# A change to a kernel

A Trainium2 kernel in raw Bass. Each change is traced through the code before it is run; then its result is given, and at the end why.

## The inputs

From the reference program:

~~~python
kernel_name = 'mk_macaron_d1_jaxref_r4_ead143'
_drawn_inputs = setup_inputs
def setup_inputs(seed: int=0):
    np.random.seed(seed)
    _w = jnp.asarray
    def _L0_attn_setup():
        import jax, jax.numpy as jnp
        import numpy as np
        B, T, D, H = (1, 1024, 256, 16)
        HD = D // H
        W_LOCAL = 64
        N_GLOBAL = 64
        key = jax.random.key(seed)
        ks = jax.random.split(key, 7)
        s = 0.02
        return {'hidden_states': jax.random.normal(ks[0], (B, T, D), dtype=jnp.float32), 'Wqkv': jax.random.normal(ks[1], (D, 3 * D), dtype=jnp.float32) * s, 'bqkv': jnp.zeros((3 * D,), dtype=jnp.float32), 'Wout': jax.random.normal(ks[2], (D, D), dtype=jnp.float32) * s, 'bout': jnp.zeros((D,), dtype=jnp.float32), 'Wg': jax.random.normal(ks[3], (D, 1), dtype=jnp.float32) * s, 'bg': jnp.zeros((1,), dtype=jnp.float32)}
    _L0_attn_in = _L0_attn_setup()
    def _L0_ffn_setup():
        import jax, jax.numpy as jnp
        import numpy as np
        import math
        EMBED_DIM = 256
        FFN_DIM = 1024
        N_EXPERTS = 8
        TOP_K = 2
        CAP_FACTOR = 1.25
        key = jax.random.key(seed)
        k0, k1, k2, k3 = jax.random.split(key, 4)
        B, S = (4, 512)
        x = jax.random.normal(k0, (B, S, EMBED_DIM), dtype=jnp.float32)
        Wr = jax.random.normal(k1, (EMBED_DIM, N_EXPERTS), dtype=jnp.float32) * 0.02
        W1 = jax.random.normal(k2, (N_EXPERTS, EMBED_DIM, FFN_DIM), dtype=jnp.float32) * 0.02
        W2 = jax.random.normal(k3, (N_EXPERTS, FFN_DIM, EMBED_DIM), dtype=jnp.float32) * 0.02
        return {'x': x, 'Wr': Wr, 'W1': W1, 'W2': W2}
    _L0_ffn_in = _L0_ffn_setup()
    _d = {'L0_attn_hidden_states': _L0_attn_in['hidden_states'], 'L0_attn_Wqkv': _L0_attn_in['Wqkv'], 'L0_attn_bqkv': _L0_attn_in['bqkv'], 'L0_attn_Wout': _L0_attn_in['Wout'], 'L0_attn_bout': _L0_attn_in['bout'], 'L0_attn_Wg': _L0_attn_in['Wg'], 'L0_attn_bg': _L0_attn_in['bg'], 'L0_ffn_Wr': _L0_ffn_in['Wr'], 'L0_ffn_W1': _L0_ffn_in['W1'], 'L0_ffn_W2': _L0_ffn_in['W2']}
    _x0 = _d['L0_attn_hidden_states']
    _d['L0_attn_hidden_states'] = jax.random.normal(jax.random.fold_in(jax.random.key(seed), 1), (4, 2048, 256), dtype=_x0.dtype)
    del _x0
    return _d
def setup_inputs(seed=0):
    import zlib
    import numpy as np
    out = dict(_drawn_inputs(seed))
    spreads = {'L0_attn_bqkv': (0.0, 0.1), 'L0_attn_bout': (0.0, 0.1)}
    factors = {'L0_attn_Wqkv': 6.934, 'L0_attn_Wg': 8.0}
    for name, (base, spread) in spreads.items():
        noise = np.random.default_rng([zlib.crc32(name.encode()), seed]).standard_normal(out[name].shape)
        drawn = base * np.exp(spread * noise) if base else spread * noise
        out[name] = jnp.asarray(drawn.astype(out[name].dtype))
    for name, factor in factors.items():
        out[name] = (out[name] * factor).astype(out[name].dtype)
    return out
~~~

## The kernel

This version passes the check below. Parts that the changes do not touch are left out, as marked.

~~~python
import concourse.bass as bass
from concourse import mybir
from contextlib import ExitStack
FP32, FP16, BF16, I32 = mybir.dt.float32, mybir.dt.float16, mybir.dt.bfloat16, mybir.dt.int32
ALU = mybir.AluOpType
ACT = mybir.ActivationFunctionType
AX = mybir.AxisListType
P = 128
BATCH, SEQ, D = 4, 2048, 256
TOK = BATCH * SEQ
HEADS, HD = 16, 16
PAIRS = HEADS // 2
WINDOW = 64
N_GLOBAL = 64
EXPERTS, FFN, TOP_K = 8, 1024, 2
CAP = -(-TOK * TOP_K * 5 // (4 * EXPERTS))
EPS = 1e-5
KD = D // P
KF = FFN // P
GROUP = 4
GTOK = GROUP * P
GROUPS = TOK // GTOK
SLOTS = 256
HALVES = SLOTS // P
TILES = (TOK * TOP_K + EXPERTS * (SLOTS - 1)) // SLOTS
FULL_TILES = TOK * TOP_K // SLOTS
# ... lines 27 to 36 left out
WORDS = 4
W_FFN = 32.0
# ... lines 39 to 43 left out
class Memory:
# ... lines 45 to 48 left out
    def sb(self, name, shape, dt=FP32):
        return self.ctx.enter_context(self.nc.sbuf_tensor(f"{self.phase}_{name}", shape, dt))
    def ps(self, name, shape=(P, 512), dt=FP32):
        return self.ctx.enter_context(self.nc.psum_tensor(f"{self.phase}_{name}", list(shape), dt))
    def sem(self, name):
        s = Memory.part.enter_context(self.nc.semaphore(f"{self.phase}_{name}"))
        self.semaphores.append(s)
        return s
    def lasting_sem(self, name):
        return self.ctx.enter_context(self.nc.semaphore(name))
class Chain:
    def __init__(self, eng, sem, base=0):
        self.eng, self.sem, self.base, self.n = eng, sem, base, 0
    def __call__(self, ins):
        self.n += 1
        ins.then_inc(self.sem, 1)
        self.eng.wait_ge(self.sem, self.base + self.n)
def constants(m):
    c = {}
    c["ident"] = m.sb("ident", [P, P])
# ... lines 69 to 78 left out
    c["in_use"] = m.sb("in_use", [1, TILES], I32)
    c["tail_of"] = m.sb("tail_of", [1, EXPERTS], I32)
    c["list_out"] = [m.lasting_sem(f"list_out{b}") for b in range(2)]
    for w in (1, 2):
        for name in (f"x_in{w}", f"added{w}"):
            c[name] = [[m.lasting_sem(f"{name}_{b}{h}") for h in range(HALVES)] for b in range(2)]
    c["w1"] = m.sb("w1", [P, EXPERTS, 2, KD * FFN], FP16)
# ... lines 86 to 102 left out
X_BUFS, XN_BUFS, W_BUFS, ROOT_BUFS = 4, 2, 3, 4
# ... lines 104 to 126 left out
def router_phase(nc, ctx, c, scratch, which, x_src, acc_d, weights, spent, cap=CAP):
# ... lines 128 to 130 left out
    two = range(2)
    x = [m.sb(f"x{b}", [P, GROUP, D]) for b in range(X_BUFS)]
    xn = [m.sb(f"xn{b}", [P, GROUP, D]) for b in range(XN_BUFS)]
    xnT = [m.sb(f"xnT{b}", [P, KD, GTOK]) for b in two]
    wr = m.sb("wr", [P, KD, EXPERTS])
    before = m.sb("before", [P, P], BF16)
# ... lines 137 to 158 left out
    psT = [m.ps(f"psT{k}") for k in range(KD)]
# ... lines 160 to 165 left out
    ordered, ORDER_LINKS = m.sem("ordered"), 3
    stats_ready, mean_ready, ve_ready, rstd_ready, shift_ready = (
        m.sem("stats_ready"), m.sem("mean_ready"), m.sem("ve_ready"), m.sem("rstd_ready"), m.sem("shift_ready"))
    xn_ready, turned, kept = m.sem("xn_ready"), m.sem("turned"), m.sem("kept")
# ... lines 170 to 225 left out
    with nc.Block() as block:
        @block.sync
        def _(sp):
# ... lines 229 to 243 left out
            def load_weights(n):
                w, e, parts = (weights["w1"], n // 2, KD) if n % 2 == 0 else (weights["w2"], n // 2, KF)
# ... lines 246 to 259 left out
            def fill_lists(name, done):
                for n in range(LIST_PAD // (P * SLOTS)):
                    sp.dma_start(scratch[name][n * P * SLOTS:(n + 1) * P * SLOTS, :].rearrange(
                        "(p s) e -> p s e", p=P), empty[:, :, :]).then_inc(done, 16)
                sp.dma_start(scratch[name][LIST_PAD:LIST_PAD + SLOTS, :].rearrange("(p s) e -> p s e", p=1),
                             empty[0:1, :, :]).then_inc(done, 16)
# ... lines 266 to 323 left out
        def _(pool):
# ... lines 325 to 344 left out
            for done in spent:
                pool.sem_clear(done)
# ... lines 347 to 372 left out
        def _(act):
            if not first_time:
# ... lines 375 to 378 left out
                act.activation(wout[:, 0, :, :], wout32[:, :, :], ACT.Copy, scale=W_ATT).then_inc(wout_hi, 1)
# ... lines 380 to 385 left out
            def normalise(g):
                b, n = g % XN_BUFS, g // XN_BUFS
                act.wait_ge(shift_ready, g + 1)
                if n > 0:
                    act.wait_ge(turned, g - XN_BUFS + 1)
                for j in range(GROUP):
                    ins = act.activation(xn[b][:, j, :], x[g % X_BUFS][:, j, :], ACT.Identity,
                                         scale=line[g % ROOT_BUFS][:, j, 0:1], bias=line[g % ROOT_BUFS][:, j, 1:2])
                ins.then_inc(xn_ready, 1)
            def keep(g):
                act.wait_ge(turned, g + 1)
# ... lines 397 to 401 left out
            def roots(g):
# ... lines 403 to 405 left out
                act.activation(root[g % 2][:, :], root[g % 2][:, :], ACT.Exp, scale=-0.5).then_inc(rstd_ready, 1)
# ... lines 407 to 409 left out
            def weights_high(n):
                act.wait_ge(w_in[n % W_BUFS], 16 * (n // W_BUFS) + 16)
                act.activation(w_parts[n % 2][:, n // 2, 0, :], w32[n % W_BUFS][:, :], ACT.Copy,
                               scale=W_FFN).then_inc(w_hi, 1)
# ... lines 414 to 428 left out
        def _(pe):
# ... lines 430 to 462 left out
            def turn(g):
# ... lines 464 to 468 left out
                for j in range(GROUP):
                    for k in range(KD):
                        ins = pe.transpose(psT[k][:, j * P:(j + 1) * P], xn[g % XN_BUFS][:, j, k * P:(k + 1) * P],
                                           c["ident"][:, :])
                ins.then_inc(turned, 1)
            def score(g):
# ... lines 475 to 479 left out
                for j in range(GROUP):
                    for k in range(KD):
                        ins = pe.matmul(psR[g % 2][:, j * EXPERTS:(j + 1) * EXPERTS],
                                        xnT[g % 2][:, k, j * P:(j + 1) * P],
                                        wr[:, k, :], start=(k == 0), stop=(k == KD - 1))
# ... lines 485 to 503 left out
            def copy_high(n):
# ... lines 505 to 507 left out
                for q in range(4):
                    ins = pe.matmul(psW[:, q, :], c["ident16"][:, :],
                                    w_parts[n % 2][:, n // 2, 0, q * FFN // 2:(q + 1) * FFN // 2], start=True, stop=True)
# ... lines 511 to 528 left out
        def _(dve):
            if not first_time:
                dve.wait_ge(wout_hi, 1)
                link = Chain(dve, bias_rows)
                link(dve.scalar_tensor_tensor(bout_lo[:, :], bout32[:, :], W_ATT, bout_hi[:, :],
                                              ALU.mult, ALU.subtract))
# ... lines 535 to 537 left out
                dve.scalar_tensor_tensor(wout[:, 1, :, :], wout32[:, :, :], W_ATT, wout[:, 0, :, :],
                                         ALU.mult, ALU.subtract).then_inc(wout_lo, 1)
# ... lines 540 to 543 left out
            def attention_low(g):
                dve.wait_ge(at_hi, g + 1)
                for k in range(KD):
                    ins = dve.tensor_tensor(atT[1][:, k, :], psA[k][:, :], atT[0][:, k, :], ALU.subtract)
# ... lines 548 to 556 left out
            def statistics(g):
# ... lines 558 to 566 left out
                dve.nop(nofuse=True)
# ... lines 568 to 584 left out
            def weights_low(n):
                dve.wait_ge(w_copied, n + 1)
                dve.scalar_tensor_tensor(w_parts[n % 2][:, n // 2, 1, :].rearrange("p (q n) -> p q n", q=4),
                                         w32[n % W_BUFS][:, :].rearrange("p (q n) -> p q n", q=4), W_FFN,
                                         psW[:, :, :], ALU.mult, ALU.subtract).then_inc(w_lo, 1)
            def choose(g):
# ... lines 591 to 594 left out
                for k in two:
# ... lines 596 to 598 left out
                    link(dve.tensor_tensor(below, of[:, :, :], wide(best[:, k, :]), ALU.subtract))
# ... lines 600 to 608 left out
                dve.tensor_tensor(ex[b][:, :, EXPERTS], best[:, 1, :], best[:, 0, :],
                                  ALU.subtract).then_inc(exp_in, 1)
# ... lines 611 to 660 left out
            link(dve.tensor_tensor(c["count"][:, :], run[:, :], c["base"][:, :], ALU.subtract))
# ... lines 662 to 664 left out
            link(dve.tensor_scalar(counts_i[:, :], count, float(SLOTS - 1), None, ALU.add))
            link(dve.tensor_scalar(counts_i[:, :], counts_i[:, :], SLOTS.bit_length() - 1, None,
# ... lines 667 to 669 left out
            link(dve.tensor_scalar(counts_i[:, :], counts_i[:, :], SLOTS.bit_length() - 1, None,
                                   ALU.arith_shift_right))
            link(dve.scalar_tensor_tensor(c["tail_of"][:, :], counts_i[:, :], float(SLOTS), c["base"][0:1, :],
# ... lines 673 to 681 left out
            link(dve.tensor_tensor(begin[:, :], tile[:, :], begin[:, :], ALU.subtract))
            link(dve.tensor_scalar(begin[:, :], begin[:, :], float(SLOTS), float(-LIST_PAD), ALU.mult, ALU.add))
# ... lines 684 to 688 left out
            link(dve.tensor_copy(c["in_use"][:, :], live[:, :]))
SEARCH_BITS = 31
SEARCH_LINKS = 5
def capacity_phase(nc, ctx, c, scratch, which, cap=CAP):
# ... lines 693 to 710 left out
    ps = m.ps("ps", [P, 512])
# ... lines 712 to 716 left out
    with nc.Block() as block:
        @block.gpsimd
        def _(pool):
            flag = pool.value_load(over_cap[0:1, 0:1], min_val=0, max_val=1)
            with pool.If(flag > 0):
# ... lines 722 to 736 left out
        def _(dve):
            flag = dve.value_load(over_cap[0:1, 0:1], min_val=0, max_val=1)
            with dve.If(flag > 0):
# ... lines 740 to 745 left out
                with dve.Fori(0, SEARCH_BITS) as i:
# ... lines 747 to 751 left out
                    t(dve.tensor_scalar(enough[:, :], ps[:, 0:1], float(cap), -1.0, ALU.is_ge, ALU.mult))
# ... lines 753 to 764 left out
                s(dve.tensor_scalar(room[:, :], ps[:, 0:1], -1.0, float(cap), ALU.mult, ALU.add))
                s(dve.tensor_tensor(room[:, :], room[:, :], ps[:, 1:2], ALU.subtract))
# ... lines 767 to 772 left out
        def _(pe):
            flag = pe.value_load(over_cap[0:1, 0:1], min_val=0, max_val=1)
            with pe.If(flag > 0):
                with pe.Fori(0, SEARCH_BITS) as i:
                    pe.wait_ge(rows_ready, i + 1)
                    pe.matmul(ps[:, 0:1], same[:, :], in_row[:, 0:1], start=True, stop=True).then_inc(sums_ready, 1)
                pe.wait_ge(rows_ready, SEARCH_BITS + 1)
                pe.matmul(ps[:, 0:1], same[:, :], in_row[:, 0:1], start=True, stop=True)
                pe.matmul(ps[:, 1:2], earlier[:, :], in_row[:, 1:2], start=True, stop=True).then_inc(sums_ready, 1)
        @block.sync
        def _(sp):
            flag = sp.value_load(over_cap[0:1, 0:1], min_val=0, max_val=1)
            with sp.If(flag > 0):
# ... lines 786 to 788 left out
                sp.wait_ge(entries_out, 16)
def ffn_phase(nc, ctx, c, scratch, which, x_src, acc_d):
    m = Memory(nc, ctx, f"ffn{which}")
    list_d = scratch[f"list{which}"]
    spare_rows = acc_d.shape[0] > TOK
    two = range(2)
    PAIRS_F = KF // 2
    wanted = [m.sb(f"wanted{b}", [P, HALVES, WORDS], I32) for b in two]
# ... lines 797 to 812 stand in the diff
    h_hi = [m.sem(f"h_hi{f}") for f in range(PAIRS_F)]
    h_lo = [m.sem(f"h_lo{f}") for f in range(PAIRS_F)]
    if not spare_rows:
        tail = m.sb("tail", [P, EXPERTS, HALVES, WORDS], I32)
        token = m.sb("token", [P, EXPERTS, HALVES])
        before = m.sb("before", [P, EXPERTS, HALVES])
        unused = m.sb("unused", [P, EXPERTS, HALVES])
        other = m.sb("other", [P, EXPERTS, HALVES])
        slot = m.sb("slot", [P, HALVES])
        number = m.sb("number", [P, SLOTS])
        under = [m.sb(f"under{b}", [P, HALVES, SLOTS], BF16) for b in two]
        one = m.sb("one", [P, 1], BF16)
        tail_in, tail_set, tail_out, counting = m.sem("tail_in"), m.sem("tail_set"), m.sem("tail_out"), m.sem("counting")
        under_ready, under_summed, tail_ready = m.sem("under_ready"), m.sem("under_summed"), m.sem("tail_ready")
    def tile_loop(eng, body, between=None):
        with eng.Fori(0, FULL_TILES // 2) as i:
            for b in two:
# ... lines 830 to 838 stand in the diff
        return list_d[bass.ds(first, SLOTS), :].rearrange("(h p) e -> p h e", p=P)
    def load_tails(eng, experts):
        for e in experts:
            eng.dma_start(tail[:, e, :, :], tail_rows(eng, e)).then_inc(tail_in, 16)
    def follows(n, by):
        return not isinstance(n, int) or n + by < TILES
    with nc.Block() as block:
        @block.sync
        def _(sp):
            def load_entries(dst, n, done):
                start = sp.value_load(c["start_of"][0:1, bass.ds(n, 1)], min_val=0, max_val=LIST_PAD)
                sp.dma_start(dst[:, :, :],
                             list_d[bass.ds(start, SLOTS), :].rearrange("(h p) e -> p h e", p=P)).then_inc(done, 16)
            def tile(n, i, b):
                if follows(n, 2):
                    sp.wait_ge(normal[b], i + 1)
                    load_entries(wanted[b], n + 2, wanted_in[b])
# ... lines 856 to 863 stand in the diff
                for e in range(EXPERTS):
                    sp.dma_start(tail_rows(sp, e), tail[:, e, :, :]).then_inc(tail_out, 16)
                sp.wait_ge(tail_out, 16 * EXPERTS)
            tile_loop(sp, tile)
        @block.gpsimd
# ... lines 869 to 875 stand in the diff
                        out=x[b][:, h, :], out_offset=None, in_=x_src[:, :],
                        in_offset=bass.IndirectOffsetOnAxis(ap=source[b][:, h:h + 1], axis=0)
                    ).then_inc(x_in[b][h], 16)
            def tile(n, i, b):
                if follows(n, 2):
                    gather(i + 1, b)
                pool.wait_ge(y_ready[b], i + 1)
                pool.wait_ge(entry_in[b], 16 * i + 16)
                for h in two:
                    pool.wait_ge(added[1 - b][h], 16 * (i + b))
                pool.nop(nofuse=True)
# ... lines 887 to 889 left out
                        out_offset=bass.IndirectOffsetOnAxis(ap=entry[b][:, h, 0:1], axis=0)
                    ).then_inc(added[b][h], 16)
                if isinstance(n, int):
                    landed(n)
            def landed(n):
                for t in (n - 1, n):
                    for h in two:
                        pool.wait_ge(added[t % 2][h], 16 * (t // 2 + 1))
                for t in range(n + 1, min(n + 3, TILES)):
                    for h in two:
                        pool.wait_ge(x_in[t % 2][h], 16 * (t // 2 + 1))
            if not spare_rows:
                pool.iota(slot[:, :], pattern=[[P, HALVES]], base=0, channel_multiplier=1,
                          allow_small_or_imprecise_dtypes=True).then_inc(tail_set, 1)
                pool.iota(number[:, :], pattern=[[1, SLOTS]], base=0, channel_multiplier=0,
                          allow_small_or_imprecise_dtypes=True).then_inc(tail_set, 1)
                pool.memset(one[:, :], 1.0).then_inc(tail_set, 1)
            for b in two:
                gather(0, b)
# ... lines 909 to 930 stand in the diff
                    for f in two:
                        col = (2 * f2 + f) * P
# ... lines 933 to 944 stand in the diff
                        if h == 0 and f % 2 == 0:
                            pe.wait_ge(h_hi[f // 2], n + 1)
                            pe.wait_ge(h_lo[f // 2], n + 1)
                        for wh, hh in terms:
                            ins = pe.matmul(psY[b][:, h * D:(h + 1) * D], hT[b][hh][:, f, h * P:(h + 1) * P],
                                            w2[:, wh, f * D:(f + 1) * D],
                                            start=(f == 0 and (wh, hh) == terms[0]),
                                            stop=(f == KF - 1 and (wh, hh) == terms[-1]))
                ins.then_inc(summed[b], 1)
            def count_under():
                pe.wait_ge(tail_set, 3)
                for e in range(EXPERTS):
                    pe.wait_ge(under_ready, e + 1)
                    for n in two:
                        for h in two:
                            ins = pe.matmul(psY[1][:, e * HALVES + n:e * HALVES + n + 1],
                                            under[e % 2][:, h, n * P:(n + 1) * P], one[:, :],
                                            start=(h == 0), stop=(h == 1))
                    ins.then_inc(under_summed, 1)
            def stir(times):
# ... lines 965 to 971 stand in the diff
            tile_loop(pe, tile)
        @block.scalar
        def _(act):
            if not spare_rows:
                load_tails(act, range(EXPERTS // 2, EXPERTS))
# ... lines 977 to 992 stand in the diff
                    act.activation(hT[b][0][:, 2 * f2:2 * f2 + 2, :].rearrange("p f n -> p (f n)"),
# ... lines 994 to 1001 stand in the diff
                    act.wait_ge(added[b][h], 16 * i)
                for h in two:
                    ins = act.activation(y[b][:, h, :], psY[b][:, h * D:(h + 1) * D], ACT.Copy,
                                         scale=entry[b][:, h, 1:2].bitcast(FP32))
# ... lines 1006 to 1012 stand in the diff
            def sources(i, b):
                dve.wait_ge(wanted_in[b], 16 * i + 16)
                for h in two:
                    dve.wait_ge(x_in[b][h], 16 * i)
# ... lines 1017 to 1026 stand in the diff
                    dve.scalar_tensor_tensor(
# ... lines 1028 to 1035 stand in the diff
                link = Chain(dve, counting)
                dve.wait_ge(tail_set, 3)
                dve.wait_ge(tail_in, 16 * EXPERTS)
                link(dve.tensor_copy(token[:, :, :], tail[:, :, :, 0]))
                link(dve.tensor_tensor(before[:, :, :], token[:, :, :],
                                       slot[:, :].unsqueeze(1).to_broadcast([P, EXPERTS, HALVES]), ALU.subtract))
                dve.tensor_scalar(unused[:, :, :], token[:, :, :], float(TOK), None, ALU.is_ge)
                for e in range(EXPERTS):
# ... lines 1044 to 1050 left out
                link(dve.tensor_tensor(other[:, :, :], psY[1][:, 0:EXPERTS * HALVES].rearrange(
                    "p (e h) -> p e h", e=EXPERTS), slot[:, :].unsqueeze(1).to_broadcast([P, EXPERTS, HALVES]), ALU.add))
                link(dve.tensor_tensor(other[:, :, :], other[:, :, :], token[:, :, :], ALU.subtract))
# ... lines 1054 to 1057 left out
            tokens_lo(0, 0)
# ... lines 1059 to 1061 left out
def qkv_phase(nc, ctx, c, scratch, weights, spent):
    m = Memory(nc, ctx, "qkv")
    two = range(2)
    NG = 3 * D + 1
    W_COLUMNS = ((0, D, W_ATT), (D, 2 * D, W_ATT * SCORE_SCALE), (2 * D, NG, W_ATT))
    x = [m.sb(f"x{b}", [P, GROUP, D]) for b in two]
    xn = [m.sb(f"xn{b}", [P, GROUP, D]) for b in two]
    xT = [[m.sb(f"xT{b}{h}", [P, KD, GTOK], FP16) for h in two] for b in two]
# ... lines 1070 to 1073 left out
    shift = [m.sb(f"shift{b}", [P, GROUP]) for b in two]
    w32 = m.sb("w32", [P, KD, NG])
    w = m.sb("w", [P, 2, KD, NG + 1], FP16)
    bias_qk = m.sb("bias_qk", [P, 4])
    bias_v = m.sb("bias_v", [P, D])
    bias_g = m.sb("bias_g", [P, 1])
    qk = [m.sb(f"qk{b}", [P, 4, 2, GTOK], FP16) for b in two]
    v32 = [m.sb(f"v32{b}", [P, GROUP, D]) for b in two]
    vrow = [m.sb(f"vrow{b}", [P, GROUP, VROW], FP16) for b in two]
    z = [m.sb(f"z{b}", [P, GROUP]) for b in two]
    gate = [m.sb(f"gate{b}", [P, GROUP, 2]) for b in two]
    psT = [m.ps(f"psT{k}") for k in range(KD)]
    psQ = [m.ps(f"psQ{k}") for k in two]
    psV = [m.ps(f"psV{k}") for k in range(GROUP)]
    def both(name):
        return [m.sem(f"{name}{b}") for b in two]
    stats_ready, mean_ready, z_ready, gate_there = (
        both("stats_ready"), both("mean_ready"), both("z_ready"), both("gate_there"))
    w_in, w_hi, w_lo, consts, chain = m.sem("w_in"), m.sem("w_hi"), m.sem("w_lo"), m.sem("consts"), m.sem("chain")
    x_in, ve_ready, rstd_ready, shift_ready, xn_ready = (
        both("x_in"), both("ve_ready"), both("rstd_ready"), both("shift_ready"), both("xn_ready"))
    turned, xT_hi, xT_lo = both("turned"), both("xT_hi"), both("xT_lo")
    qk_sum, qk_hi, qk_lo = both("qk_sum"), both("qk_hi"), both("qk_lo")
    qk_out, v_out, gate_out = both("qk_out"), both("v_out"), both("gate_out")
    v_sum, v_ready, v_hi, v_rows = both("v_sum"), both("v_ready"), both("v_hi"), both("v_rows")
    exp_ready, gate_ready = both("exp_ready"), both("gate_ready")
# ... lines 1100 to 1103 left out
    with nc.Block() as block:
        @block.sync
        def _(sp):
            sp.dma_start(w32[:, :, 0:3 * D], weights["wqkv"].rearrange("(k p) n -> p k n", p=P)).then_inc(w_in, 16)
            sp.dma_start(w32[:, :, 3 * D:NG], weights["wg"].rearrange("(k p) n -> p k n", p=P),
                         allow_slow_non_contiguous=True).then_inc(w_in, 16)
            sp.dma_start(bias_qk[:, :], weights["bqkv"][0:2 * D].rearrange("(c p) -> p c", p=P),
                         allow_slow_non_contiguous=True).then_inc(w_in, 16)
            sp.dma_start(bias_v[:, :], weights["bqkv"][2 * D:3 * D].partition_broadcast(P)).then_inc(w_in, 16)
# ... lines 1113 to 1117 left out
            def store(i, s):
# ... lines 1119 to 1121 left out
                for half in two:
                    rows = scratch["qs" if half == 0 else "ks"].rearrange("(r p h) t -> r p h t", h=2, p=P)
                    first = tok if half == 0 else padded
                    for r in range(KD):
# ... lines 1126 to 1145 left out
        def _(pool):
# ... lines 1147 to 1160 left out
            def split_values(i, s):
# ... lines 1162 to 1164 left out
                pool.nop(nofuse=True)
                for part in two:
                    for j in range(GROUP):
# ... lines 1168 to 1172 left out
                        else:
                            ins = pool.tensor_tensor(lo, v, hi, ALU.subtract)
# ... lines 1175 to 1178 left out
            def step(i, s):
                if group_exists(i, s + 2):
                    root(i, s + 2)
                if s == -1:
                    for done in spent:
                        pool.sem_clear(done)
# ... lines 1185 to 1188 left out
        def _(act):
            act.wait_ge(w_in, 80)
            for lo, hi, scale in W_COLUMNS:
                ins = act.activation(w[:, 0, :, lo:hi], w32[:, :, lo:hi], ACT.Copy, scale=scale)
            ins.then_inc(w_hi, 1)
            def normalise(i, s):
                i, b = group_turn(i, s)
                act.wait_ge(shift_ready[b], i + 1)
                act.wait_ge(turned[b], i)
                for j in range(GROUP):
                    ins = act.activation(xn[b][:, j, :], x[b][:, j, :], ACT.Identity,
                                         scale=rstd[b][:, j:j + 1], bias=shift[b][:, j:j + 1])
                ins.then_inc(xn_ready[b], 1)
            def high(i, s):
                i, b = group_turn(i, s)
                act.wait_ge(turned[b], i + 1)
                for k in range(KD):
                    ins = act.activation(xT[b][0][:, k, :], psT[k][:, :], ACT.Copy)
                ins.then_inc(xT_hi[b], 1)
            def queries_keys(i, s):
                i, b = group_turn(i, s)
                act.wait_ge(qk_out[b], 64 * i)
                for n in range(4):
                    act.wait_ge(qk_sum[n % 2], 4 * i + 2 * b + n // 2 + 1)
                    act.activation(qk[b][:, n, 0, :], psQ[n % 2][:, :], ACT.Identity,
                                   bias=bias_qk[:, n:n + 1]).then_inc(qk_hi[n % 2], 1)
            def gates(i, s):
                i, b = group_turn(i, s)
                act.wait_ge(v_ready[b], i + 1)
                for j in range(GROUP):
                    ins = act.activation(z[b][:, j:j + 1], psV[j][:, D:D + 1], ACT.Exp, scale=-1.0,
                                         bias=bias_g[:, :])
# ... lines 1221 to 1232 left out
        def _(pe):
            pe.wait_ge(w_lo, 1)
            terms = ((0, 0), (0, 1), (1, 0))
            def turn(i, s):
                i, b = group_turn(i, s)
                pe.wait_ge(xn_ready[b], i + 1)
                pe.wait_ge(xT_lo[1 - b], i + b)
                for j in range(GROUP):
                    for k in range(KD):
                        ins = pe.transpose(psT[k][:, j * P:(j + 1) * P], xn[b][:, j, k * P:(k + 1) * P],
                                           c["ident"][:, :])
                ins.then_inc(turned[b], 1)
            def queries_keys(i, s):
                i, b = group_turn(i, s)
                pe.wait_ge(xT_lo[b], i + 1)
                for n in range(4):
                    pe.wait_ge(qk_lo[n % 2], 4 * i + 2 * b + n // 2)
                    for k in range(KD):
                        for wh, xh in terms:
                            ins = pe.matmul(psQ[n % 2][:, :], w[:, wh, k, n * P:(n + 1) * P], xT[b][xh][:, k, :],
                                            start=(k == 0 and (wh, xh) == terms[0]),
                                            stop=(k == KD - 1 and (wh, xh) == terms[-1]))
                    ins.then_inc(qk_sum[n % 2], 1)
            def values(i, s):
                i, b = group_turn(i, s)
                pe.wait_ge(exp_ready[1 - b], i + b)
                for j in range(GROUP):
                    for k in range(KD):
                        for wh, xh in terms:
                            ins = pe.matmul(psV[j][:, 0:D + 1], xT[b][xh][:, k, j * P:(j + 1) * P],
                                            w[:, wh, k, 2 * D:NG],
                                            start=(k == 0 and (wh, xh) == terms[0]),
                                            stop=(k == KD - 1 and (wh, xh) == terms[-1]))
# ... lines 1266 to 1275 left out
        def _(dve):
            def weights_low():
                dve.wait_ge(w_hi, 1)
                for lo, hi, scale in W_COLUMNS:
                    ins = dve.scalar_tensor_tensor(w[:, 1, :, lo:hi], w32[:, :, lo:hi], scale, w[:, 0, :, lo:hi],
                                                   ALU.mult, ALU.subtract)
# ... lines 1282 to 1292 left out
            def variance(i, s):
                i, b = group_turn(i, s)
                dve.wait_ge(stats_ready[b], i + 1)
                dve.nop(nofuse=True)
# ... lines 1297 to 1302 left out
            def shifts(i, s):
                i, b = group_turn(i, s)
                dve.wait_ge(rstd_ready[b], i + 1)
                dve.scalar_tensor_tensor(shift[b][:, :], mv[b][:, :, 0], -1.0, rstd[b][:, :],
                                         ALU.mult, ALU.mult).then_inc(shift_ready[b], 1)
            def low(i, s):
                i, b = group_turn(i, s)
                dve.wait_ge(xT_hi[b], i + 1)
                for k in range(KD):
                    ins = dve.tensor_tensor(xT[b][1][:, k, :], psT[k][:, :], xT[b][0][:, k, :], ALU.subtract)
                ins.then_inc(xT_lo[b], 1)
            def queries_keys(i, s, chunks):
                i, b = group_turn(i, s)
                for n in chunks:
                    dve.wait_ge(qk_hi[n % 2], 4 * i + 2 * b + n // 2 + 1)
                    dve.scalar_tensor_tensor(qk[b][:, n, 1, :], psQ[n % 2][:, :], bias_qk[:, n:n + 1],
                                             qk[b][:, n, 0, :], ALU.add, ALU.subtract).then_inc(qk_lo[n % 2], 1)
            def values(i, s):
# ... lines 1321 to 1323 left out
                for j in range(GROUP):
                    ins = dve.tensor_tensor(v32[b][:, j, :], psV[j][:, 0:D], bias_v[:, :], ALU.add)
# ... lines 1326 to 1356 left out
def attention_phase(nc, ctx, c, scratch, spent):
    m = Memory(nc, ctx, "att")
    two, four = range(2), range(4)
# ... lines 1360 to 1376 left out
    shift = [m.sb(f"shift{b}", [P, 2, 2]) for b in two]
# ... lines 1378 to 1383 left out
    parts = [m.sb(f"parts{b}", [P, 4, 2, HD]) for b in two]
    out = [m.sb(f"out{b}", [P, TILES_S, 2, 2, 2, HD]) for b in two]
    psS = m.ps("psS", [P, 4, 512])
    psT = [m.ps(f"psT{b}", [P, 4, P]) for b in two]
    psO = [m.ps(f"psO{b}", [P, 512]) for b in two]
    GLOBAL = 2 * LOCAL
    def both(name):
        return [m.sem(f"{name}{b}") for b in two]
# ... lines 1392 to 1396 left out
    scored, exped, used = each("scored"), each("exped"), each("used")
    peaked, lowered, exped_g = both("peaked"), both("lowered"), both("exped_g")
    inverted, shared = both("inverted"), both("shared")
    turned, kept, split, p_hi = both("turned"), both("kept"), both("split"), m.sem("p_hi")
# ... lines 1401 to 1439 left out
    with nc.Block() as block:
        @block.gpsimd
        def _(pool):
# ... lines 1443 to 1449 left out
            for done in spent:
                pool.sem_clear(done)
            def split_high(i, s):
# ... lines 1453 to 1456 left out
                pool.wait_ge(used[s % 4], use(i, s, 4))
# ... lines 1458 to 1461 left out
                pool.tensor_tensor(probT[s % 4][1][:, :, :].rearrange("p k n -> p (k n)"), prob32[b][:, :],
                                   probT[s % 4][0][:, :, :].rearrange("p k n -> p (k n)"),
                                   ALU.subtract).then_inc(split[BY_POOL], 1)
# ... lines 1465 to 1482 left out
        def _(sp):
# ... lines 1484 to 1547 left out
            def turn_over(i, new_batch):
                for b in two:
# ... lines 1550 to 1553 left out
                    sp.wait_ge(used[3], use(i, DUOS_S * (b + 1) - 1, 4) + 1)
# ... lines 1555 to 1568 left out
        def _(pe):
# ... lines 1570 to 1588 left out
            def turn(i, s):
# ... lines 1590 to 1599 left out
                pe.transpose(psT[b][:, 3, :], probG[s // 2 % 2][:, b, :, :].rearrange("p u n -> p (u n)"),
                             c["ident"][:, :]).then_inc(turned[b], 1)
            def values(i, s):
# ... lines 1603 to 1609 left out
                pe.wait_ge(split[by(s)], split_so_far(i, s) + 1)
# ... lines 1611 to 1625 left out
                ins.then_inc(used[s % 4], 1)
# ... lines 1627 to 1638 left out
        def _(act):
            def keep(i, s):
                i, s = duo(i, s)
                b, n = s % 2, split_so_far(i, s)
                act.wait_ge(turned[b], use(i, s, 2) + 1)
                if by(s) == BY_DVE:
                    act.wait_ge(used[s % 4], use(i, s, 4))
                    dst = probT[s % 4][0][:, :, :].rearrange("p k n -> p (k n)")
                else:
                    if reused(i, s):
                        act.wait_ge(split[BY_POOL], n - 1)
                    dst = prob32[sum(by(m) == BY_POOL for m in range(s)) % 2][:, :]
                act.activation(dst, psT[b][:, :, :].rearrange("p k n -> p (k n)"), ACT.Copy).then_inc(kept[by(s)], 1)
            def exps(i, s):
# ... lines 1653 to 1655 left out
                if reused(i, s):
                    act.wait_ge(turned[s % 2], use(i, s, 2) - 1)
                for u in two:
                    ins = act.activation(prob[bank][:, u * LOCAL:(u + 1) * LOCAL], psS[:, bank, u * LOCAL:(u + 1) * LOCAL], ACT.Exp,
                                         bias=shift[s // 2 % 2][:, s % 2, u:u + 1])
# ... lines 1661 to 1684 left out
        def _(dve):
# ... lines 1686 to 1708 left out
            def lower_global(i, s):
# ... lines 1710 to 1712 left out
                if reused(i, s):
                    dve.wait_ge(turned[0], use(i, s, 2) - 1)
                dve.tensor_tensor(probG[b][:, :, :, :], scores_global(s),
                                  peak[b][:, :, :].unsqueeze(3).to_broadcast([P, 2, 2, N_GLOBAL]),
                                  ALU.subtract).then_inc(lowered[b], 1)
            def low(i, s):
                i, s = duo(i, s)
                dve.wait_ge(kept[BY_DVE], split_so_far(i, s) + 1)
                dve.tensor_tensor(probT[s % 4][1][:, :, :].rearrange("p k n -> p (k n)"),
                                  psT[s % 2][:, :, :].rearrange("p k n -> p (k n)"),
                                  probT[s % 4][0][:, :, :].rearrange("p k n -> p (k n)"),
                                  ALU.subtract).then_inc(split[BY_DVE], 1)
# ... lines 1725 to 1731 left out
            def invert(i, s):
                _, _, b, n, sums = bank_of(i, s)
                dve.wait_ge(used[s % 4], n + 1)
# ... lines 1735 to 1767 left out
def macaron(nc, x, wqkv, bqkv, wout, bout, wg, bg, wr, w1, w2, out):
# ... lines 1769 to 1782 left out
    with ExitStack() as ctx:
# ... lines 1784 to 1794 left out
        used = list(Memory.semaphores)
# ... lines 1796 to 1799 left out
        used = list(Memory.semaphores)
# ... lines 1801 to 1804 left out
        used = list(Memory.semaphores)
# ... lines 1806 to 1826 left out
~~~

## The check

Each version is built for the chip and then run in the instruction-level simulator with its race detector on. The run must end, and the outputs must be finite and agree with the reference within bounds. A version can fail by a data race, a semaphore race, a deadlock, NaN or inf, wrong values, a read of memory that it has not written, or a refusal by the build. The simulator fills memory that was never written with NaN and refuses most reads of bytes that still belong to an earlier tile.

## Change 1, to the kernel above

~~~diff
--- before.py
+++ after.py
@@ -797,16 +797,17 @@
     source = [m.sb(f"source{b}", [P, HALVES], I32) for b in two]
     entry = [m.sb(f"entry{b}", [P, HALVES, WORDS], I32) for b in two]
     x = [m.sb(f"x{b}", [P, HALVES, D]) for b in two]
-    xT = [[m.sb(f"xT{b}{h}", [P, KD, SLOTS], FP16) for h in two] for b in two]
+    xn = [m.sb(f"xn{b}", [P, HALVES, D]) for b in two]
+    parts = [m.sb(f"parts{b}", [P, HALVES, 2, D], FP16) for b in two]
+    xT = [m.sb(f"xT{b}", [P, 2, KD, SLOTS], FP16) for b in two]
     hT = [[m.sb(f"hT{b}{h}", [P, KF, SLOTS], FP16) for h in two] for b in two]
     y = [m.sb(f"y{b}", [P, HALVES, D]) for b in two]
-    psT = m.ps("psT")
     psH = [m.ps(f"psH{f}") for f in range(PAIRS_F)]
     psY = [m.ps(f"psY{b}") for b in two]
     def both(name):
         return [m.sem(f"{name}{b}") for b in two]
     wanted_in, source_ready, normal = both("wanted_in"), both("source_ready"), both("normal")
-    entry_in, turned, xT_hi, xT_lo = both("entry_in"), both("turned"), both("xT_hi"), both("xT_lo")
+    entry_in, split, turned = both("entry_in"), both("split"), both("turned")
     summed, y_ready = both("summed"), both("y_ready")
     x_in, added = c[f"x_in{which}"], c[f"added{which}"]
     hidden = [m.sem(f"hidden{f}") for f in range(PAIRS_F)]
@@ -830,9 +831,10 @@
                 body(2 * i + b, i, b)
         if between is not None:
             between()
-        for n in range(FULL_TILES, TILES):
-            used = eng.value_load(c["in_use"][0:1, n:n + 1], min_val=0, max_val=1)
-            with eng.If(used > 0):
+        with ExitStack() as nested:
+            for n in range(FULL_TILES, TILES):
+                used = eng.value_load(c["in_use"][0:1, n:n + 1], min_val=0, max_val=1)
+                nested.enter_context(eng.If(used > 0))
                 body(n, n // 2, n % 2)
     def tail_rows(eng, e):
         first = eng.value_load(c["tail_of"][0:1, e:e + 1], min_val=0, max_val=LIST_PAD)
@@ -856,8 +858,18 @@
                 for h in two:
                     sp.wait_ge(added[b][h], 16 * i)
                 load_entries(entry[b], n, entry_in[b])
+                if follows(n, 1):
+                    turn_tokens(i + b, 1 - b, n)
+            def turn_tokens(i, b, done):
+                sp.wait_ge(split[b], i + 1)
+                sp.wait_ge(hidden[PAIRS_F - 1], done)
+                for h in two:
+                    sp.dma_start_transpose(
+                        xT[b][:, :, :, h * P:(h + 1) * P].rearrange("p a k n -> p (a k) n"),
+                        parts[b][:, h, :, :].rearrange("p a d -> p (a d)")).then_inc(turned[b], 16)
             for b in two:
                 load_entries(wanted[b], b, wanted_in[b])
+            turn_tokens(0, 0, 0)
             if not spare_rows:
                 load_tails(sp, range(EXPERTS // 2))
                 sp.wait_ge(tail_ready, 1)
@@ -869,7 +881,7 @@
         def _(pool):
             def gather(i, b):
                 pool.wait_ge(source_ready[b], i + 1)
-                pool.wait_ge(turned[b], i)
+                pool.wait_ge(normal[b], i)
                 pool.nop(nofuse=True)
                 for h in two:
                     pool.indirect_dma_start(
@@ -909,22 +921,12 @@
             tile_loop(pool, tile, lambda: landed(FULL_TILES - 1))
         @block.tensor
         def _(pe):
-            def turn_tokens(i, b):
-                pe.wait_ge(normal[b], i + 1)
-                pe.wait_ge(xT_hi[1 - b], i + b)
-                pe.wait_ge(xT_lo[1 - b], i + b)
-                for k in range(KD):
-                    for h in two:
-                        ins = pe.transpose(psT[:, k * SLOTS + h * P:k * SLOTS + (h + 1) * P],
-                                           x[b][:, h, k * P:(k + 1) * P], c["ident"][:, :])
-                ins.then_inc(turned[b], 1)
             def tile(n, i, b):
                 e = pe.value_load(c["expert_of"][0:1, bass.ds(n, 1)], min_val=0, max_val=EXPERTS - 1)
                 w1 = c["w1"][:, bass.ds(e, 1), :, :].rearrange("p a h n -> p (a h) n")
                 w2 = c["w2"][:, bass.ds(e, 1), :, :].rearrange("p a h n -> p (a h) n")
                 terms = ((0, 0), (0, 1), (1, 0))
-                pe.wait_ge(xT_hi[b], i + 1)
-                pe.wait_ge(xT_lo[b], i + 1)
+                pe.wait_ge(turned[b], 32 * i + 32)
                 for f2 in range(PAIRS_F):
                     pe.wait_ge(h_hi[f2], n)
                     pe.wait_ge(h_lo[f2], n)
@@ -933,12 +935,10 @@
                         for k in range(KD):
                             for wh, xh in terms:
                                 ins = pe.matmul(psH[f2][:, f * SLOTS:(f + 1) * SLOTS],
-                                                w1[:, wh, k * FFN + col:k * FFN + col + P], xT[b][xh][:, k, :],
+                                                w1[:, wh, k * FFN + col:k * FFN + col + P], xT[b][:, xh, k, :],
                                                 start=(k == 0 and (wh, xh) == terms[0]),
                                                 stop=(k == KD - 1 and (wh, xh) == terms[-1]))
                     ins.then_inc(hidden[f2], 1)
-                if follows(n, 1):
-                    turn_tokens(i + b, 1 - b)
                 pe.wait_ge(y_ready[b], i)
                 for h in two:
                     for f in range(KF):
@@ -965,7 +965,6 @@
                 for _ in range(times):
                     pe.matmul(psH[0][:, :], c["w1"][:, 0, 0, 0:P], c["w1"][:, 0, 0, 0:2 * SLOTS], start=True, stop=True)
             stir(STIR_FFN)
-            turn_tokens(0, 0)
             if not spare_rows:
                 count_under()
             stir(STIR)
@@ -977,16 +976,13 @@
             def normalise(i, b, h):
                 if h == 0:
                     act.wait_ge(wanted_in[b], 16 * i + 16)
+                    act.wait_ge(turned[b], 32 * i)
                 act.wait_ge(x_in[b][h], 16 * i + 16)
-                ins = act.activation(x[b][:, h, :], x[b][:, h, :], ACT.Identity,
-                                     scale=wanted[b][:, h, 2:3].bitcast(FP32),
-                                     bias=wanted[b][:, h, 3:4].bitcast(FP32))
+                scale, shift = wanted[b][:, h, 2:3].bitcast(FP32), wanted[b][:, h, 3:4].bitcast(FP32)
+                act.activation(parts[b][:, h, 0, :], x[b][:, h, :], ACT.Identity, scale=scale, bias=shift)
+                ins = act.activation(xn[b][:, h, :], x[b][:, h, :], ACT.Identity, scale=scale, bias=shift)
                 if h == 1:
                     ins.then_inc(normal[b], 1)
-            def tokens_hi(i, b):
-                act.wait_ge(turned[b], i + 1)
-                act.activation(xT[b][0][:, :, :].rearrange("p k n -> p (k n)"), psT[:, :],
-                               ACT.Copy).then_inc(xT_hi[b], 1)
             def tile(n, i, b):
                 for f2 in range(PAIRS_F):
                     act.wait_ge(hidden[f2], n + 1)
@@ -994,8 +990,6 @@
                                    psH[f2][:, :], ACT.Relu).then_inc(h_hi[f2], 1)
                     if f2 < 2 and follows(n, 1):
                         normalise(i + b, 1 - b, f2)
-                if follows(n, 1):
-                    tokens_hi(i + b, 1 - b)
                 act.wait_ge(summed[b], i + 1)
                 act.wait_ge(entry_in[b], 16 * i + 16)
                 for h in two:
@@ -1006,7 +1000,6 @@
                 ins.then_inc(y_ready[b], 1)
             for h in two:
                 normalise(0, 0, h)
-            tokens_hi(0, 0)
             tile_loop(act, tile)
         @block.vector
         def _(dve):
@@ -1017,10 +1010,9 @@
                 dve.tensor_scalar(source[b][:, :], wanted[b][:, :, 0], TOK - 1, None,
                                   ALU.bitwise_and).then_inc(source_ready[b], 1)
             def tokens_lo(i, b):
-                dve.wait_ge(xT_hi[b], i + 1)
-                dve.tensor_tensor(xT[b][1][:, :, :].rearrange("p k n -> p (k n)"), psT[:, :],
-                                  xT[b][0][:, :, :].rearrange("p k n -> p (k n)"),
-                                  ALU.subtract).then_inc(xT_lo[b], 1)
+                dve.wait_ge(normal[b], i + 1)
+                dve.tensor_tensor(parts[b][:, :, 1, :], xn[b][:, :, :], parts[b][:, :, 0, :],
+                                  ALU.subtract).then_inc(split[b], 1)
             def tile(n, i, b):
                 for f2 in range(PAIRS_F):
                     dve.wait_ge(h_hi[f2], n + 1)
@@ -1028,8 +1020,8 @@
                         hT[b][1][:, 2 * f2:2 * f2 + 2, :].rearrange("p f n -> p (f n)"), psH[f2][:, :], 0.0,
                         hT[b][0][:, 2 * f2:2 * f2 + 2, :].rearrange("p f n -> p (f n)"),
                         ALU.max, ALU.subtract).then_inc(h_lo[f2], 1)
-                if follows(n, 1):
-                    tokens_lo(i + b, 1 - b)
+                    if f2 == 1 and follows(n, 1):
+                        tokens_lo(i + b, 1 - b)
                 if follows(n, 2):
                     sources(i + 1, b)
             def fill_tails():
~~~

### Trace

1. The diff, hunk by hunk.
   - Buffers: adds `xn` (fp32), `parts` (fp16), a merged `xT[b]` of [P, 2, KD, SLOTS]; drops `psT`, `xT_hi`, `xT_lo`; adds `split`.
   - `tile_loop`: the tail Ifs become nested.
   - SP: `turn_tokens` issues two DMA transposes, each adding 16 to `turned[b]`.
   - Pool: `gather` waits on `normal[b]` instead of `turned[b]`.
   - PE: loses its transposes and waits for `turned[b]` at `32 * i + 32`.
   - ACT: `normalise` writes `parts` hi and `xn`; `tokens_hi` goes.
   - DVE: `tokens_lo` writes `parts` lo, and moves to `f2 == 1`.

2. Space. Per partition, `xn` adds 2·2·256·4 = 4096 bytes and `parts` adds 2·2·2·256·2 = 4096. `xT` stays at 4096. The growth is 8 KiB; the total cannot be formed from the printed lines. One PSUM bank is freed.

3. Transpose operands. The source `parts[b][:, h, :, :]` becomes [128, 512] fp16, contiguous in a row. The destination is [128, 4, 128]: a steps 512 elements and k steps 256, so (a k) merges with step 256. Column a·256 + k·128 + p goes to partition p of block 2a + k, which is `xT[b][p, a, k, h*P + token]`. PE reads `xT[b][:, xh, k, :]`, with contraction over p, so the values match. The Trainium skill's DMA page asks for HWDGE, a 2-byte dtype, an SBUF destination, a partition count in multiples of 16 and 32-byte alignment. SP, fp16 and 128 partitions meet the first four; `h*P` is 256 bytes, so the half offset keeps the base's alignment.

4. Could the two transposes in flight corrupt each other? The skill warns about different descriptor streams. Both are issued from SP, and the gathers are not transposing. No second stream appears.

5. Counts on `turned[b]`. At i = 0, PE waits for 32, which needs both halves in full. The next pair on that b needs `split[b]` = 2, which needs `normal[b]` = 2, and that `normalise` waited for `turned[b]` at 32. Thus pairs never overlap on one semaphore. At tile 62, i = 31, the wait is 1024 = 32·32. These counts close.

6. Reuse of `xT`. SP in tile n fills `xT[1-b]` for n+1, last read by tile n-1. It waits for `hidden[PAIRS_F - 1]` at n, the increment on the last hidden matmul of tile n-1. At n = 0 the wait is 0, on an unused buffer. The TensorE page states that matmuls complete in order, so every earlier read is finished.

7. Reuse of `parts`, `xn` and `x`. `normalise` waits for `turned[b]` at 32·i, so the old transposes have read `parts`; those were issued after `split[b]`, so DVE had read `xn`. `tokens_lo` waits for `normal[b]`, incremented by the second activation of half 1 after both activations of each half in ScalarE's FIFO. `gather(i + 1, b)` waits for `normal[b]` = i + 1, after both readers of `x[b]`. `wanted[b]` is reloaded after the same count. These close.

8. Deadlock? In tile 0, ACT finishes `h_hi[0]`, normalises half 0 of tile 1, finishes `h_hi[1]`, normalises half 1 and raises `normal[1]`. DVE at `f2 == 1` has issued `h_lo[1]` before it waits for `normal[1]`; it then raises `split[1]`. SP waits for `split[1]` = 1 and `hidden` = 0, then transposes. PE in tile 1 waits for `turned[1]` = 32. No arc returns to tile 1. At the start SP waits for `split[0]` before it loads its tails, and DVE's `tokens_lo(0, 0)` is printed ahead of lines 1059 to 1061. The call of `fill_tails` is not printed, so its place relative to `tokens_lo` rests on left-out lines.

9. Nested Ifs. `FULL_TILES` = 64 and `TILES` = 18424 // 256 = 71, so seven levels. Nesting equals the old separate Ifs if `in_use` is a prefix of ones; the lines that form `live` are left out. Every engine uses the same structure.

10. Who waits for the last prefetch? Let L be the last tile run. For L < 70, `follows(L, 1)` holds, so SP issues transposes for L+1. In a Fori trip the test is always true, so tile 63 issues tile 64's pair too. The only waits on `turned` are PE's in tile L+1 and ACT's in `normalise` for L+3. Neither runs when L+1 is not in use. Does SP wait afterwards? Its block ends with `tile_loop(sp, tile)`, without a `between`. Does Pool? `landed(n)` waits for `added` and for `x_in` of n+1 and n+2, not for `turned`.

11. Did the old code leave this open? Its transposes were PE instructions, followed by `tokens_hi` and `tokens_lo`, which ACT and DVE awaited in tile L. The removed block therefore closed its own work inside tile L. The other prefetches also close: `wanted_in` is awaited in `sources`, `x_in` in `landed`, `entry_in` by ACT in its tile. Only the new transposes lack a consumer.

12. Does another chain imply completion? SP's later instructions in this block do not: the DMA page says that only the full completion semaphore shows that the data landed, and that queue order does not. PE's and Pool's last waits concern tile L, whose `turned` pair is the preceding one.

13. How many tiles run? There are 16384 assignments to 8 experts, and 71 tiles only cover the worst padding. All 71 in use would need each expert's remainder to be extreme; with ordinary counts L stays below 70. The open pair thus exists on practically any draw.

14. What meets it? `m.sem` puts `turned` into `self.semaphores`; `macaron` takes `used = list(Memory.semaphores)`, and later phases run `for done in spent: pool.sem_clear(done)`. Pool's clear has no printed ordering after the 32 increments of the last pair. The transposes also still read `parts` and write `xT`, whose space a later phase may reuse, but the allocation contexts are left out. The exact assignment of `used` to phases, and anything the block's end does about DMAs, are also left out. The explicit closing waits `landed` and `sp.wait_ge(tail_out, 16 * EXPERTS)` show that this code itself awaits its DMAs.

15. Weighing. Values, counts and buffer reuse within the loop hold. The one fault found is the unawaited pair for tile L+1: its increments of `turned` may be unordered with the later clear, if the block's end does not cover DMAs. A data race on reused space is the second possible form. The forecast is a semaphore race, with moderate doubt because the clearing order and block end are not shown.

Verdict before the run: it fails with a semaphore race (chance of passing: 37 in 100).

### Result

The version failed with a semaphore race.

~~~text
SemaphoreRace: The program ends on core 0 but no engine of the core is ordered after these semaphore increments. Wait for each on core 0 before the program ends (a plain Pool drain also waits for Pool's own DMAs):
  semaphore $222 ffn2_turned0: SP (I-17941) (incremented it to 1104), SP (I-17942) (incremented it to 1120)
~~~

## Trying a fix

Steps 10 and 14 found this fault. In `ffn2_turned0`, 1104 and 1120 are the pair to 32·35, tile 68, so tile 67 ran last. SP must await the unused pair after the Fori trips and in each tail tile; SP issues it and always gets there.

~~~diff
--- before.py
+++ after.py
@@ -861,4 +861,6 @@
                 if follows(n, 1):
                     turn_tokens(i + b, 1 - b, n)
+                    if isinstance(n, int):
+                        sp.wait_ge(turned[1 - b], 32 * (i + b) + 32)
             def turn_tokens(i, b, done):
                 sp.wait_ge(split[b], i + 1)
@@ -877,5 +879,5 @@
                     sp.dma_start(tail_rows(sp, e), tail[:, e, :, :]).then_inc(tail_out, 16)
                 sp.wait_ge(tail_out, 16 * EXPERTS)
-            tile_loop(sp, tile)
+            tile_loop(sp, tile, lambda: sp.wait_ge(turned[0], 32 * (FULL_TILES // 2) + 32))
         @block.gpsimd
         def _(pool):
~~~

After the Fori, 32·33 = 1056 covers tile 64's pair; in tile 67 the wait is 32·34 + 32 = 1120. Tile 70 issues none. Each wait depends only on transposes SP has already issued, so it adds no cycle. Both FFN phases share the lines. The remaining risk is a fault hidden behind this one, such as wrong values or a race over reused space, which seems smaller than the case for passing. Chance of passing: 85 in 100.

The patched version passed the check.

The pass confirms that the `ffn2_turned0` pair was the fault, and the check found no second one behind it on its input; the patched version was not run on a chip. The patch cures it. It also holds SP after the Fori trips and in tail tiles, even where the next tile runs, giving up the overlap of that transpose pair with SP's next entry loads. Pool's `landed` was another place. No run tested either hunk alone.

## Why change 1 failed

The rule is the message's: some engine must be ordered after every increment of a DMA before the program ends. The DMA page supplies the reason: only the full completion count shows that the data landed.

In the earlier kernel the tokens were turned by PE transposes, with no DMA to leave open.

The unused tile's data feeds no output. The failing version was not run on a chip, so the run does not show what transposes still in flight at the program's end do there.

The trace in hindsight. The trace's forecast was right. Step 10 decided it, with step 12 ruling out an implied order. Step 14 expected the meeting point to be a later phase's clear ("Pool's clear has no printed ordering"); the message names the program's end and reports no clear.

Step 11 is false in "closed its own work inside tile L": the old `tokens_lo` raised `xT_lo` for tile L+1, and the waits for that count stand only in PE's later tiles.

The result answers step 15's doubt whether the block's end covers these DMAs: at the end of `ffn2` it did not. Step 12 is false in "Pool's last waits concern tile L": `landed` also awaits `x_in` for tiles L+1 and L+2, as step 10 says. Those waits cover the gathers and not the transposes, so its conclusion holds. Steps 8, 9 and 14 rested in part on left-out lines; the patched version's pass bears out the order in step 8 and the nesting in step 9 for the checked input.

To carry over. When a DMA's consumer may be skipped, as with a prefetch for a next iteration that does not run, check that on that path too some engine is ordered after all of the DMA's increments before the program ends. A wait for the full completion count does this; for Pool's own DMAs the message also names a plain Pool drain.
